# Graph-biased attention block with RMS norms, SiLU feed-forward and layer norm

A Trainium2 kernel in raw Bass, and a series of changes to it. Each change is traced through the code, then its result is given.

The kernel works through the batch in blocks of two graphs, 512 tokens or four tiles of 128, with block 0 and the last block peeled off around a two-block loop on each engine. SP issues the loads and stores. The tensor engine multiplies in three passes over operands held as a float32r high half and a low remainder, which the scalar, vector and gpsimd engines produce. Attention runs as 16 head-and-graph steps, with the projections of later pairs and of the next block's first pair spread over them by `PARTS`, and the final norms of each block but the last run during the following block. Nothing but explicit semaphores orders the engines, most of them as running counts per block, and PSUM banks and several SBUF tiles are reused under those counts.

## The inputs

The reference program's inputs, by name, type and shape:

~~~text
x: float32 [32, 256, 384]
adj: float32 [32, 256, 256]
L0_gnn_wq: float32 [384, 384]
L0_gnn_bq: float32 [384]
L0_gnn_wk: float32 [384, 384]
L0_gnn_bk: float32 [384]
L0_gnn_wv: float32 [384, 384]
L0_gnn_bv: float32 [384]
L0_gnn_wo: float32 [384, 384]
L0_gnn_bo: float32 [384]
L0_gnn_w1: float32 [384, 1536]
L0_gnn_b1: float32 [1536]
L0_gnn_w2: float32 [1536, 384]
L0_gnn_b2: float32 [384]
L0_gnn_alpha1: float32 [384]
L0_gnn_gamma1: float32 [384]
L0_gnn_alpha2: float32 [384]
L0_gnn_gamma2: float32 [384]
~~~

## The kernel

This version passes the check below. Parts that the changes do not touch are left out, as marked.

~~~python
from contextlib import ExitStack
import concourse.bass as bass
from concourse import mybir
F32 = mybir.dt.float32
F32R = mybir.dt.float32r
ALU = mybir.AluOpType
ACT = mybir.ActivationFunctionType
P = 128
RMS_EPS = 1e-6
LN_EPS = 1e-5
def resnorm_kernel(nc, x, x_t, adj, wq, bq, wk, bk, wv, bv, wo, bo, w1, b1, w2, b2,
                   alpha1, gamma1, alpha2, gamma2, out):
    B, N, D = x.shape
    F = w1.shape[1]
    H = 8
    DH = D // H
    NPAIR = H // 2
    PW = 64 + DH
    KT = D // P
    FT = F // P
    BPB = 2
    TB = BPB * N
    NT = TB // P
    QT = N // P
    NBLK = B // BPB
    STEPS = H * BPB
    T_LAG, C_LAG = 3, 4
    LAST = STEPS + C_LAG
    TAIL = 14
    SLOTS = T_LAG + 1
    SCALE = float(DH) ** -0.5
    QK0, VP, QKP = 2, NT, 2 * (NPAIR - 1)
    PROJ = QK0 + VP + QKP
    PARTS = (3, 3, 1, 2, 1, 2, 1, 2, 1, 2, 1, 1, 1, 1, 1, 1)
    assert sum(PARTS) == NPAIR * 2 * KT
    assert N == 256 and D == 384 and B % BPB == 0 and PROJ % 2 == 0
    xf = x.rearrange("b n d -> (b n) d")
    outf = out.rearrange("b n d -> (b n) d")
    adj_v = adj.rearrange("b (t p) k -> p (b t) k", p=P)
    with ExitStack() as ctx:
        cursor = [nc.sbuf_base + (-nc.sbuf_base) % 64]
        def put(name, shape, dt=F32, at=None):
            size = 4
            for n in shape[1:]:
                size *= n
            if at is None:
                at = cursor[0]
                cursor[0] += size + (-size) % 32
            return nc.alloc_sbuf_tensor_at(name, shape, dt, offset=at)
        def sem(name):
            return ctx.enter_context(nc.semaphore(name))
# ... lines 52 to 60 left out
        g1c, hb1 = put("g1c", [P, KT]), put("hb1", [P, FT])
        mhalf = put("mhalf", [P, 1])
        nmax, rsum, rrec = [put(n, [P, STEPS * QT]) for n in ("nmax", "rsum", "rrec")]
        ss1, ms1, r1 = [put(n, [P, NT]) for n in ("ss1", "ms1", "r1")]
        ss2, ms2, r2 = [put(n, [P, NT]) for n in ("ss2", "ms2", "r2")]
        sw, nmean, sv, msv, rstd = [put(n, [P, NT]) for n in ("sw", "nmean", "sv", "msv", "rstd")]
        v_h, v_l = put("v_h", [P, NT, D], F32R), put("v_l", [P, NT, D], F32R)
        nadj = put("nadj", [P, NT, N])
        xt_h, xt_l, xt_raw = [], [], []
        for n in range(2):
            xt_h.append(put(f"xt_h{n}", [P, KT, TB], F32R))
            xt_raw.append(put(f"xt_raw{n}", [P, KT, TB], at=cursor[0]))
            xt_l.append(put(f"xt_l{n}", [P, KT, TB], F32R))
        over_x1 = cursor[0]
        x1 = put("x1", [P, NT, D])
        xg = put("xg", [P, 2, D])
        junk = put("junk", [P, D])
        qh0, ql0, kh0, kl0 = [put(n, [P, TB], F32R) for n in ("qh0", "ql0", "kh0", "kl0")]
        over_ctx = cursor[0]
        ctx_h, ctx_l = put("ctx_h", [P, NPAIR, TB], F32R), put("ctx_l", [P, NPAIR, TB], F32R)
        g_h = put("g_h", [P, 4, TB], F32R, at=over_ctx)
        g_l = put("g_l", [P, 4, TB], F32R, at=over_ctx + 4 * TB * 4)
        over_att = cursor[0]
        qh1, ql1, kh1, kl1 = [put(n, [P, TB], F32R) for n in ("qh1", "ql1", "kh1", "kl1")]
        prob = put("prob", [P, SLOTS, QT * N])
# ... lines 86 to 91 left out
        EARLY = 3
        LATE = 2 * D
# ... lines 94 to 97 left out
        psum = ctx.enter_context(nc.psum_tensor("psum", [P, 8, 512], F32))
        PROJ_BANK, SCORE_BANK, PT_BANK, CTX_BANK = (0, 1), (2, 3), (4, 5), (6, 7)
        WO_BANK = (2, 3, 4, 5)
        X1T_BANK = (6, 7, 2)
        F1_BANK = (3, 2)
        F2_BANK = (4, 5, 6, 7)
        WO_CHUNKS, W1_CHUNKS, W2_CHUNKS = NPAIR // 2, KT * (F // LATE), FT // 2
        NCHUNK = EARLY + WO_CHUNKS + W1_CHUNKS + W2_CHUNKS
        w_in = [sem(f"w_in{n}") for n in range(NCHUNK)]
        const_in = sem("const_in")
        xt_in = [sem(f"xt_in{k}") for k in range(KT)]
        adj_in = sem("adj_in")
        x_in = [sem(f"x_in{t}") for t in range(NT)]
        xg_in = [sem(f"xg_in{t}") for t in range(2)]
        out_dma = [sem(f"out_dma{t}") for t in range(NT)]
        dve_past, pool_past = sem("dve_past"), sem("pool_past")
        zero_done = sem("zero_done")
        const_done = sem("const_done")
        ident_done = sem("ident_done")
        first_hi, first_lo = [sem(f"first_hi{k}") for k in range(KT)], [sem(f"first_lo{k}") for k in range(KT)]
        wh_done = sem("wh_done")
        wl_done = sem("wl_done")
        proj_done = sem("proj_done")
        sc_done = sem("sc_done")
        pt_done = sem("pt_done")
        av_done = sem("av_done")
        wo_done = sem("wo_done")
        x1t_done = sem("x1t_done")
        f1_done = sem("f1_done")
        f2_step = sem("f2_step")
        f2_done = sem("f2_done")
        proj_h = sem("proj_h")
# ... lines 130 to 165 left out
        rstd_done = sem("rstd_done")
        def since(eng, semaphore, count):
            if not (isinstance(count, int) and count <= 0):
                eng.wait_ge(semaphore, count)
        def parts_at(s):
            if s >= STEPS:
                return []
            n = sum(PARTS[:s])
            return [(1 + m // (2 * KT), m // KT % 2, m % KT) for m in range(n, n + PARTS[s])]
        def projected_before(s):
            return [(p, which) for p, which, k in parts_at(s - 1) if k == KT - 1] if s > 0 else []
        chunks = [("wq", 0), ("wk", 0), ("wv", 0)] + [("wo", n) for n in range(WO_CHUNKS)] \
            + [("w1", n) for n in range(W1_CHUNKS)] + [("w2", n) for n in range(W2_CHUNKS)]
        WO_WHOLE = EARLY + WO_CHUNKS
        W1_WHOLE = [WO_WHOLE + (k + 1) * (F // LATE) for k in range(KT)]
        W2_WHOLE = [W1_WHOLE[-1] + n + 1 for n in range(W2_CHUNKS)]
        def stage_of(c):
            return stage[c if c < EARLY else EARLY + (c - EARLY) % 2]
        def chunk_at(s):
            c = EARLY + s - 1
            return c if s >= 1 and c < NCHUNK else None
        def chunk_parts(c):
            name, n = chunks[c]
            s = stage_of(c)
            if name in ("wq", "wk"):
                h, l = (wq_h, wq_l) if name == "wq" else (wk_h, wk_l)
                parts = []
                for a in range(2):
                    src = s[:, 0:KT * D].rearrange("p (r a d) -> p r a d", a=2, d=DH)[:, :, a, :]
                    dst = [w[:, :, :].rearrange("p k (r c) -> p (k r) c", r=NPAIR)[:, :, 64 * a:64 * a + DH]
                           for w in (h, l)]
                    parts.append((src, *dst))
                return parts
            if name == "wv":
                return [(s[:, 0:KT * D].rearrange("p (k n) -> p k n", k=KT), wv_h[:, :, :], wv_l[:, :, :])]
            if name == "wo":
                v = s[:, :].rearrange("p (r n) -> p r n", r=2)
                return [(v[0:PW], wo_h[0:PW, 2 * n:2 * n + 2, :], wo_l[0:PW, 2 * n:2 * n + 2, :])]
            if name == "w1":
                k, m = divmod(n * LATE, F)
                return [(s[:, :], w1_h[:, k, m:m + LATE], w1_l[:, k, m:m + LATE])]
            v = s[:, :].rearrange("p (g n) -> p g n", g=2)
            return [(v, w2_h[:, 2 * n:2 * n + 2, :], w2_l[:, 2 * n:2 * n + 2, :])]
        pair_biases = [(bq, nbq), (bk, bkc), (bv, bvc)]
        NCONST = 2 * len(pair_biases) + 2 + 6
        block = ctx.enter_context(nc.Block())
        @block.sync
        def _(sp):
            def load_chunk(c):
                name, n = chunks[c]
                s = stage_of(c)
                if c >= EARLY + 2:
                    sp.wait_ge(wl_done, c - 1)
                if name in ("wq", "wk", "wv"):
                    w = {"wq": wq, "wk": wk, "wv": wv}[name]
                    sp.dma_start(s[:, 0:KT * D].rearrange("p (k n) -> p k n", k=KT),
                                 w.rearrange("(k p) n -> p k n", p=P)).then_inc(w_in[c], 16)
                elif name == "wo":
                    v = s[:, :].rearrange("p (r n) -> p r n", r=2)
                    src = wo.rearrange("(r a d) n -> a d r n", r=NPAIR, a=2)
                    for a in range(2):
                        sp.dma_start(v[64 * a:64 * a + DH], src[a, :, 2 * n:2 * n + 2, :]).then_inc(w_in[c], 16)
                elif name == "w1":
                    k, m = divmod(n * LATE, F)
                    sp.dma_start(s[:, :], w1[k * P:(k + 1) * P, m:m + LATE]).then_inc(w_in[c], 16)
                else:
                    sp.dma_start(s[:, :].rearrange("p (g n) -> p g n", g=2),
                                 w2[2 * n * P:2 * (n + 1) * P, :].rearrange("(g p) n -> p g n", p=P)
                                 ).then_inc(w_in[c], 16)
            def load_xt(i, odd, k):
                sp.dma_start(xt_raw[odd][:, k, :], x_t[k * P:(k + 1) * P, bass.ds(i * TB, TB)])\
                    .then_inc(xt_in[k], 16)
            def load_adj(i):
                sp.dma_start(nadj[:, :, :], adj_v[:, bass.ds(i * NT, NT), :]).then_inc(adj_in, 16)
            def load_x(dst, i, t, arrived):
                sp.dma_start(dst, xf[bass.ds(i * TB + t * P, P), :]).then_inc(arrived, 16)
            def loads_and_stores(i, odd, tail=True, more=True):
                if more:
                    sp.wait_ge(proj_done, i * PROJ if tail else QK0)
                    for k in range(KT):
                        if tail:
                            sp.wait_ge(xt_done, (i - 1) * KT + k + 1)
                        load_xt(i + 1, 1 - odd, k)
                if tail:
                    j = i - 1
                    for t in range(2):
                        sp.wait_ge(w_done, j * NT + t + 1)
                        load_x(xg[:, t, :], j, t + 2, xg_in[t])
                    for t in range(NT):
                        sp.wait_ge(out_done, j * NT + t + 1)
                        sp.dma_start(outf[bass.ds(j * TB + t * P, P), :], x1[:, t, :]).then_inc(out_dma[t], 16)
                else:
                    for c in range(EARLY, NCHUNK):
                        load_chunk(c)
                    sp.wait_ge(wl_done, NCHUNK)
                for t in range(NT):
                    since(sp, out_dma[t], i * 16)
                    load_x(x1[:, t, :], i, t, x_in[t])
                if more:
                    sp.wait_ge(max_done, i * (STEPS * QT) + STEPS * QT)
                    load_adj(i + 1)
                for t in range(2):
                    since(sp, w_done, i * NT - NT + t + 3)
                    load_x(xg[:, t, :], i, t, xg_in[t])
            for k in range(KT):
                load_xt(0, 0, k)
                if k == 0:
                    load_chunk(0)
            load_chunk(1)
            load_chunk(2)
            sp.wait_ge(zero_done, 1)
            for dram, tile in pair_biases:
                src = dram.rearrange("(r a d) -> a d r", r=NPAIR, a=2)
                for a in range(2):
                    sp.dma_start(tile[64 * a:64 * a + DH, :], src[a], allow_slow_non_contiguous=True).then_inc(const_in, 16)
            sp.dma_start(g1c[:, :], gamma1.rearrange("(k p) -> p k", p=P), allow_slow_non_contiguous=True).then_inc(const_in, 16)
            sp.dma_start(hb1[:, :], b1.rearrange("(f p) -> p f", p=P), allow_slow_non_contiguous=True).then_inc(const_in, 16)
            for tile, dram in ((bo_bc, bo), (gb2_bc, gamma1), (a1_bc, alpha1), (a2_bc, alpha2),
                               (g2_bc, gamma2), (junk, b2)):
                sp.dma_start(tile[:, :], dram.partition_broadcast(P)).then_inc(const_in, 16)
            load_adj(0)
            loads_and_stores(0, 0, tail=False)
# ... lines 288 to 292 left out
            for t in range(2):
                sp.wait_ge(w_done, j * NT + t + 1)
                load_x(xg[:, t, :], j, t + 2, xg_in[t])
            for t in range(NT):
                sp.wait_ge(out_done, j * NT + t + 1)
                sp.dma_start(outf[j * TB + t * P:j * TB + (t + 1) * P, :], x1[:, t, :]).then_inc(out_dma[t], 16)
            for t in range(NT):
                sp.wait_ge(out_dma[t], 16 * NBLK)
        @block.gpsimd
        def _(pool):
            def split_xt(i, odd, k):
                pool.wait_ge(xt_in[k], i * 16 + 16)
                pool.sem_inc(pool_past, 1)
                raw, high, low = xt_raw[odd][:, k, :], xt_h[odd][:, k, :], xt_l[odd][:, k, :]
                pool.tensor_scalar(high, raw, 1.0, 0.0, ALU.mult, ALU.add).then_inc(xt_hi, 1)
                pool.wait_ge(xt_hi, (i - 1) * KT + k + 1)
                pool.tensor_tensor(low, raw, high.bitcast(F32), ALU.subtract).then_inc(xt_done, 1)
            def first_split(k):
                pool.wait_ge(xt_in[k], 16)
                pool.tensor_scalar(xt_h[0][:, k, :], xt_raw[0][:, k, :], 1.0, 0.0, ALU.mult, ALU.add)\
                    .then_inc(first_hi[k], 1)
                pool.wait_ge(first_hi[k], 1)
                pool.tensor_tensor(xt_l[0][:, k, :], xt_raw[0][:, k, :], xt_h[0][:, k, :].bitcast(F32), ALU.subtract)\
                    .then_inc(first_lo[k], 1)
            def negate_adj(i):
                pool.wait_ge(adj_in, i * 16 + 16)
                pool.sem_inc(pool_past, 1)
                pool.tensor_scalar(nadj[:, :, :], nadj[:, :, :], -1.0, 0.0, ALU.mult, ALU.add).then_inc(nadj_done, 1)
            def normalise(i, s):
                pool.wait_ge(rec_done, i * STEPS + s + 1)
                pool.sem_inc(pool_past, 1)
                for q in range(QT):
                    c = s * QT + q
                    last = pool.tensor_scalar(prob[:, s % SLOTS, q * N:(q + 1) * N], prob[:, s % SLOTS, q * N:(q + 1) * N],
                                              rrec[:, c:c + 1], 0.0, ALU.mult, ALU.add)
                last.then_inc(prob_done, 1)
            def add_bo(i, t):
                pool.wait_ge(x_in[t], i * 16 + 16)
                pool.tensor_tensor(x1[:, t, :], x1[:, t, :], bo_bc[:, :], ALU.add).then_inc(x_done, 1)
            def add_xg(j, t):
                pool.wait_ge(xg_in[t % 2], j * 32 + 16 * (t // 2) + 16)
                pool.tensor_tensor(xg[:, t % 2, :], xg[:, t % 2, :], g2_bc[:, :], ALU.add).then_inc(xg_done, 1)
            def rsqrt_mean(sums, mean, root, t, eps, mean_done, root_done, count):
                pool.sem_inc(pool_past, 1)
                pool.tensor_scalar(mean[:, t:t + 1], sums[:, t:t + 1], 1.0 / D, eps, ALU.mult, ALU.add)\
                    .then_inc(mean_done, 1)
                pool.wait_ge(mean_done, count)
                pool.tensor_tensor(root[:, t:t + 1], mean[:, t:t + 1], mhalf[:, 0:1], ALU.pow).then_inc(root_done, 1)
            def norm1_root(i, t):
                pool.wait_ge(sq1_done, i * NT + t + 1)
                rsqrt_mean(ss1, ms1, r1, t, RMS_EPS, ms1_done, r1_done, i * NT + t + 1)
            def add_b2(i, t):
                pool.wait_ge(x1t_done, i * KT + KT)
                pool.tensor_tensor(x1[:, t, :], x1[:, t, :], gb2_bc[:, :], ALU.add).then_inc(x1b_done, 1)
            def norm2_root(j, t):
                pool.wait_ge(sq2_done, j * NT + t + 1)
                rsqrt_mean(ss2, ms2, r2, t, RMS_EPS, ms2_done, r2_done, j * NT + t + 1)
            def layer_mean(j, t):
                pool.wait_ge(w_done, j * NT + t + 1)
                pool.sem_inc(pool_past, 1)
                pool.tensor_scalar(nmean[:, t:t + 1], sw[:, t:t + 1], -1.0 / D, 0.0, ALU.mult, ALU.add)\
                    .then_inc(nmean_done, 1)
            def layer_root(j, t):
                pool.wait_ge(var_done, j * NT + t + 1)
                rsqrt_mean(sv, msv, rstd, t, LN_EPS, msv_done, rstd_done, j * NT + t + 1)
            def tail_step(j, s):
                if s == 0:
                    for t in range(NT):
                        norm2_root(j, t)
                for t in range(NT):
                    if s == (2, 3, 6, 7)[t]:
                        layer_mean(j, t)
                    if s == (5, 6, 9, 10)[t]:
                        layer_root(j, t)
                if s in (4, 5):
                    add_xg(j, s - 2)
            def work(i, odd, tail=True, more=True):
                for s in range(STEPS):
                    if tail:
# ... lines 372 to 379 left out
                for t in range(NT):
                    add_b2(i, t)
                if more:
                    negate_adj(i + 1)
                for t in range(2):
                    add_xg(i, t)
            pool.memset(mhalf[:, :], -0.5)
            pool.memset(ident[:, :], 0.0).then_inc(ident_done, 1)
            pool.wait_ge(ident_done, 1)
            pool.affine_select(out=ident[:, :], in_=ident[:, :], compare_op=ALU.not_equal, fill=1.0, base=0,
                               pattern=[[-1, P]], channel_multiplier=1).then_inc(ident_done, 1)
            first_split(0)
            first_split(2)
            pool.wait_ge(const_in, 16 * NCONST)
            pool.tensor_scalar(nbq[:, :], nbq[:, :], -SCALE, 0.0, ALU.mult, ALU.add)
            pool.tensor_scalar(hb1[:, :], hb1[:, :], 0.5, 0.0, ALU.mult, ALU.add)
            pool.tensor_tensor(gb2_bc[:, :], gb2_bc[:, :], junk[:, :], ALU.add).then_inc(const_done, 1)
            negate_adj(0)
            work(0, 0, tail=False)
            with pool.Fori(1, NBLK - 2, 2) as i:
                work(i, 1)
                work(i + 1, 0)
# ... lines 402 to 405 left out
        def _(act):
            def weights_high(c):
                act.wait_ge(w_in[c], 32 if chunks[c][0] == "wo" else 16)
                for staged, high, _ in chunk_parts(c):
                    last = act.activation(high, staged, ACT.Copy, scale=-SCALE if c == 0 else 1.0)
                last.then_inc(wh_done, 1)
            def proj_high(n, bank, dst, bias=None):
                act.wait_ge(proj_done, n + 1)
                src = psum[0:dst.shape[0], bank, 0:dst.shape[1]]
                if bias is None:
                    act.activation(dst, src, ACT.Copy).then_inc(proj_h, 1)
                else:
                    act.activation(dst, src, ACT.Identity, bias=bias).then_inc(proj_h, 1)
            def qk_high(i, p, which):
                n = i * PROJ + (which if p == 0 else QK0 + VP + 2 * (p - 1) + which)
                since(act, sc_done, i * STEPS + 4 * (p - 1))
                proj_high(n, PROJ_BANK[which], (qh, kh)[which][p % 2][0:PW, :], (nbq, bkc)[which][0:PW, p:p + 1])
            def v_high(i, t):
                since(act, av_done, i * STEPS)
                proj_high(i * PROJ + QK0 + t, PROJ_BANK[t % 2], v_h[:, t, :])
            def exponentials(i, s):
                for q in range(QT):
                    c = s * QT + q
                    act.wait_ge(max_done, i * (STEPS * QT) + c + 1)
                    part = prob[:, s % SLOTS, q * N:(q + 1) * N]
                    act.activation(part, part, ACT.Exp, bias=nmax[:, c:c + 1], scale=-1.0,
                                   accum_out=rsum[:, c:c + 1]).then_inc(exp_done, 1)
            def pt_high(i, s):
                act.wait_ge(pt_done, i * STEPS + s + 1)
                since(act, av_done, i * STEPS + s - 1)
                act.activation(pt_h[:, s % 2, :], psum[:, PT_BANK[s % 2], :], ACT.Copy).then_inc(pt_hi, 1)
            def ctx_high(i, hd):
                p, a = hd // 2, hd % 2
                m = 64 if a == 0 else DH
                act.wait_ge(av_done, i * STEPS + 2 * hd + 2)
                act.activation(ctx_h[64 * a:64 * a + m, p, :], psum[0:m, CTX_BANK[hd % 2], :], ACT.Identity,
                               bias=bvc[64 * a:64 * a + m, p:p + 1]).then_inc(ctx_hi, 1)
            def square1(i, t):
                act.wait_ge(t1_done, i * NT + t + 1)
                act.activation(psum[:, WO_BANK[t], 0:D], x1[:, t, :], ACT.Square,
                               accum_out=ss1[:, t:t + 1]).then_inc(sq1_done, 1)
            def x1t_high(i, k):
                act.wait_ge(x1t_done, i * KT + k + 1)
                act.activation(x1t_h[:, k, :], psum[:, X1T_BANK[k], :], ACT.Identity,
                               bias=g1c[:, k:k + 1]).then_inc(x1t_hi, 1)
            def silu_terms(i, f):
                act.wait_ge(f1_done, i * FT + f + 1)
                if f >= 2:
                    act.wait_ge(g_lo, i * FT + f - 1)
                src = psum[:, F1_BANK[f % 2], :]
                act.activation(tnh[:, f % 2, :], src, ACT.Tanh, bias=hb1[:, f:f + 1], scale=0.5)
                act.activation(sil[:, f % 2, :], src, ACT.Identity, bias=hb1[:, f:f + 1], scale=0.5)\
                    .then_inc(tz_done, 1)
            def hidden_high(i, f):
                act.wait_ge(g_done, i * FT + f + 1)
                if f >= 4:
                    act.wait_ge(f2_step, i * 8 + f - 3)
                act.activation(g_h[:, f % 4, :], sil[:, f % 2, :], ACT.Copy).then_inc(g_hi, 1)
            def square2(j, t):
                act.wait_ge(z_done, j * NT + t + 1)
                act.activation(psum[:, F2_BANK[t], 0:D], x1[:, t, :], ACT.Square,
                               accum_out=ss2[:, t:t + 1]).then_inc(sq2_done, 1)
            def variance(j, t):
                act.wait_ge(nmean_done, j * NT + t + 1)
                since(act, var_done, j * NT + t)
                act.activation(junk[:, :], x1[:, t, :], ACT.Square, bias=nmean[:, t:t + 1],
                               accum_out=sv[:, t:t + 1]).then_inc(var_done, 1)
            def tail_step(j, s):
                if s == 0:
                    for t in range(NT):
                        square2(j, t)
                for t in range(NT):
                    if s == (6, 7, 10, 11)[t]:
                        variance(j, t)
            def work(i, odd, tail=True, more=True):
                for s in range(LAST + 1):
                    if tail:
                        tail_step(i - 1, s)
                    for p, which in projected_before(s):
                        if p < NPAIR:
                            qk_high(i, p, which)
                        elif more:
                            qk_high(i + 1, 0, which)
                    if s >= C_LAG + 2 and (s - C_LAG) % 2 == 0:
                        ctx_high(i, (s - C_LAG - 2) // 2)
                    if T_LAG <= s < STEPS + T_LAG:
                        pt_high(i, s - T_LAG)
                    if s < STEPS:
                        exponentials(i, s)
                    if not tail and chunk_at(s) is not None:
                        weights_high(chunk_at(s))
                if more:
                    v_high(i + 1, 0)
                for t in range(NT):
                    square1(i, t)
                if more:
                    v_high(i + 1, 1)
                for k in range(KT):
                    x1t_high(i, k)
                if more:
                    for t in range(2, NT):
                        v_high(i + 1, t)
                for f in range(FT):
                    silu_terms(i, f)
                    hidden_high(i, f)
            act.wait_ge(ident_done, 1)
            act.activation(r1[:, 0:1], mhalf[:, 0:1], ACT.Exp)
            act.wait_ge(zero_done, 1)
            for c in range(EARLY):
                weights_high(c)
                if c == 0:
                    act.wait_ge(xt_in[1], 16)
                    act.activation(xt_h[0][:, 1, :], xt_raw[0][:, 1, :], ACT.Copy).then_inc(first_hi[1], 1)
            act.wait_ge(const_done, 1)
            for which in range(2):
                qk_high(0, 0, which)
            for t in range(NT):
                v_high(0, t)
            work(0, 0, tail=False)
            with act.Fori(1, NBLK - 2, 2) as i:
                work(i, 1)
                work(i + 1, 0)
# ... lines 528 to 531 left out
        def _(dve):
            def low(dst, src, bias, high, done):
                if bias is None:
                    dve.tensor_tensor(dst, src, high.bitcast(F32), ALU.subtract).then_inc(done, 1)
                else:
                    dve.scalar_tensor_tensor(out=dst, in0=src, scalar=bias, in1=high.bitcast(F32),
                                             op0=ALU.add, op1=ALU.subtract).then_inc(done, 1)
            def weights_low(c):
                dve.wait_ge(wh_done, c + 1)
                for staged, high, lo in chunk_parts(c):
                    if c == 0:
                        last = dve.scalar_tensor_tensor(out=lo, in0=staged, scalar=-SCALE, in1=high.bitcast(F32),
                                                        op0=ALU.mult, op1=ALU.subtract)
                    else:
                        last = dve.tensor_tensor(lo, staged, high.bitcast(F32), ALU.subtract)
                last.then_inc(wl_done, 1)
            def qk_low(i, p, which):
                n = i * PROJ + (which if p == 0 else QK0 + VP + 2 * (p - 1) + which)
                dve.wait_ge(proj_h, n + 1)
                low((ql, kl)[which][p % 2][0:PW, :], psum[0:PW, PROJ_BANK[which], :],
                    (nbq, bkc)[which][0:PW, p:p + 1], (qh, kh)[which][p % 2][0:PW, :], proj_l)
            def v_low(i, t):
                dve.wait_ge(proj_h, i * PROJ + QK0 + t + 1)
                low(v_l[:, t, :], psum[:, PROJ_BANK[t % 2], 0:D], None, v_h[:, t, :], proj_l)
            def maxima(i, s):
# ... lines 557 to 568 left out
            def reciprocals(i, s):
                dve.wait_ge(exp_done, i * (STEPS * QT) + (s + 1) * QT)
                dve.reciprocal(rrec[:, s * QT:(s + 1) * QT], rsum[:, s * QT:(s + 1) * QT]).then_inc(rec_done, 1)
            def pt_low(i, s):
                dve.wait_ge(pt_hi, i * STEPS + s + 1)
                low(pt_l[:, s % 2, :], psum[:, PT_BANK[s % 2], :], None, pt_h[:, s % 2, :], pt_lo)
            def ctx_low(i, hd):
                p, a = hd // 2, hd % 2
                m = 64 if a == 0 else DH
                dve.wait_ge(ctx_hi, i * H + hd + 1)
                low(ctx_l[64 * a:64 * a + m, p, :], psum[0:m, CTX_BANK[hd % 2], :],
                    bvc[64 * a:64 * a + m, p:p + 1], ctx_h[64 * a:64 * a + m, p, :], ctx_lo)
            def residual1(i, t):
                dve.wait_ge(wo_done, i * NT + t + 1)
                dve.wait_ge(x_done, i * NT + t + 1)
                dve.tensor_tensor(x1[:, t, :], psum[:, WO_BANK[t], 0:D], x1[:, t, :], ALU.add).then_inc(t1_done, 1)
            def norm1(i, t):
                dve.wait_ge(r1_done, i * NT + t + 1)
                dve.scalar_tensor_tensor(out=x1[:, t, :], in0=x1[:, t, :], scalar=r1[:, t:t + 1], in1=a1_bc[:, :],
                                         op0=ALU.mult, op1=ALU.mult).then_inc(x1_done, 1)
            def x1t_low(i, k):
                dve.wait_ge(x1t_hi, i * KT + k + 1)
                low(x1t_l[:, k, :], psum[:, X1T_BANK[k], :], g1c[:, k:k + 1], x1t_h[:, k, :], x1t_lo)
            def hidden(i, f):
                dve.wait_ge(tz_done, i * FT + f + 1)
                dve.scalar_tensor_tensor(out=sil[:, f % 2, :], in0=tnh[:, f % 2, :], scalar=1.0, in1=sil[:, f % 2, :],
                                         op0=ALU.add, op1=ALU.mult).then_inc(g_done, 1)
                dve.wait_ge(g_hi, i * FT + f + 1)
                low(g_l[:, f % 4, :], sil[:, f % 2, :], None, g_h[:, f % 4, :], g_lo)
            def residual2(j, t):
                dve.wait_ge(f2_done, j * NT + t + 1)
                dve.wait_ge(x1b_done, j * NT + t + 1)
                dve.tensor_tensor(x1[:, t, :], psum[:, F2_BANK[t], 0:D], x1[:, t, :], ALU.add).then_inc(z_done, 1)
            def times_alpha2(j, t):
                dve.wait_ge(sq2_done, j * NT + t + 1)
                dve.tensor_tensor(x1[:, t, :], x1[:, t, :], a2_bc[:, :], ALU.mult).then_inc(za_done, 1)
            def residual3(j, t):
                dve.wait_ge(za_done, j * NT + t + 1)
                dve.wait_ge(r2_done, j * NT + t + 1)
                dve.wait_ge(xg_done, j * NT + t + 1)
                dve.scalar_tensor_tensor(out=x1[:, t, :], in0=x1[:, t, :], scalar=r2[:, t:t + 1],
                                         in1=xg[:, t % 2, :], op0=ALU.mult, op1=ALU.add,
                                         accum_out=sw[:, t:t + 1]).then_inc(w_done, 1)
            def layer_norm(j, t):
                dve.wait_ge(rstd_done, j * NT + t + 1)
                dve.tensor_scalar(x1[:, t, :], x1[:, t, :], nmean[:, t:t + 1], rstd[:, t:t + 1],
                                  ALU.add, ALU.mult).then_inc(out_done, 1)
            def tail_step(j, s):
                if s in (1, 2):
                    times_alpha2(j, 2 * s - 2)
                    times_alpha2(j, 2 * s - 1)
                for t in range(NT):
                    if s == (3, 4, 7, 8)[t]:
                        residual3(j, t)
                    if s == (8, 9, 12, 13)[t]:
                        layer_norm(j, t)
            def work(i, odd, tail=True, more=True):
                for s in range(LAST + 1):
                    if tail and s == 0:
# ... lines 628 to 667 left out
            for w in (wq_h, wq_l, wk_h, wk_l):
                gaps = w[:, :, :].rearrange("p k (r c) -> p (k r) c", r=NPAIR)[:, :, DH:64]
                last = dve.memset(gaps.bitcast(F32), 0.0)
            for s in stage[EARLY:]:
                last = dve.memset(s[32:64, :], 0.0)
            last.then_inc(zero_done, 1)
            for c in range(EARLY):
                weights_low(c)
                if c == 0:
                    dve.wait_ge(first_hi[1], 1)
                    low(xt_l[0][:, 1, :], xt_raw[0][:, 1, :], None, xt_h[0][:, 1, :], first_lo[1])
            for which in range(2):
                qk_low(0, 0, which)
            for t in range(NT):
                v_low(0, t)
            work(0, 0, tail=False)
            with dve.Fori(1, NBLK - 2, 2) as i:
                work(i, 1)
                work(i + 1, 0)
            work(NBLK - 1, 1, more=False)
            for t in range(NT):
                residual2(NBLK - 1, t)
            for s in range(1, TAIL):
                tail_step(NBLK - 1, s)
        @block.tensor
        def _(pe):
            def three(o, ah, al, bh, bl, start=True, stop=True):
                pe.matmul(o, ah, bh, start=start, stop=False)
                pe.matmul(o, ah, bl, start=False, stop=False)
                return pe.matmul(o, al, bh, start=False, stop=stop)
            def qk_part(i, odd, p, which, k, first=False):
                n = i * PROJ + (which if p == 0 else QK0 + VP + 2 * (p - 1) + which)
                if k == 0:
                    since(pe, proj_l, n - 1)
                if p == 0 and first:
                    pe.wait_ge(first_lo[k], 1)
                elif p == 0:
                    pe.wait_ge(xt_done, (i - 1) * KT + k + 1)
                wh, wl = ((wq_h, wq_l), (wk_h, wk_l))[which]
                cols = slice(p * PW, (p + 1) * PW)
                last = three(psum[0:PW, PROJ_BANK[which], :], wh[:, k, cols], wl[:, k, cols],
                             xt_h[odd][:, k, :], xt_l[odd][:, k, :], start=(k == 0), stop=(k == KT - 1))
                if k == KT - 1:
                    last.then_inc(proj_done, 1)
            def v_tile(i, odd, t):
                n = i * PROJ + QK0 + t
                since(pe, proj_l, n - 1)
                tok = slice(t * P, (t + 1) * P)
                for k in range(KT):
                    last = three(psum[:, PROJ_BANK[t % 2], 0:D], xt_h[odd][:, k, tok], xt_l[odd][:, k, tok],
                                 wv_h[:, k, :], wv_l[:, k, :], start=(k == 0), stop=(k == KT - 1))
                last.then_inc(proj_done, 1)
            def scores(i, s):
                p, a, b = s // 4, s // 2 % 2, s % 2
                if s % 4 == 0:
                    pe.wait_ge(proj_l, i * PROJ + (2 if p == 0 else QK0 + VP + 2 * p))
                if s >= 2:
                    pe.wait_ge(max_done, i * (STEPS * QT) + (s - 1) * QT)
# ... lines 726 to 734 left out
            def transposes(i, s):
                pe.wait_ge(prob_done, i * STEPS + s + 1)
                if s >= 2:
                    pe.wait_ge(pt_lo, i * STEPS + s - 1)
                else:
                    since(pe, sq2_done, i * NT - NT + s + 1)
                for kt in range(QT):
                    for q in range(QT):
                        last = pe.transpose(psum[:, PT_BANK[s % 2], kt * N + q * P:kt * N + (q + 1) * P],
                                            prob[:, s % SLOTS, q * N + kt * P:q * N + (kt + 1) * P], ident[:, :])
                last.then_inc(pt_done, 1)
            def context(i, s):
                hd, b = s // 2, s % 2
                m = 64 if hd % 2 == 0 else DH
                if s == 0:
                    pe.wait_ge(proj_l, i * PROJ + QK0 + VP)
                if b == 0:
                    if hd >= 2:
# ... lines 753 to 763 left out
            def out_proj(i, t, pairs):
# ... lines 765 to 770 left out
                for p in pairs:
                    if t == 0:
                        pe.wait_ge(ctx_lo, i * H + 2 * (p + 1))
                        pe.wait_ge(wl_done, WO_WHOLE)
                    last = three(psum[:, WO_BANK[t], 0:D], ctx_h[0:PW, p, tok], ctx_l[0:PW, p, tok],
                                 wo_h[0:PW, p, :], wo_l[0:PW, p, :], start=(p == 0), stop=(p == NPAIR - 1))
                if pairs[-1] == NPAIR - 1:
                    last.then_inc(wo_done, 1)
            def x1_transposes(i, t):
                pe.wait_ge(x1_done, i * NT + t + 1)
                if t == 0:
                    pe.wait_ge(sq1_done, i * NT + 1)
                for k in range(KT):
                    last = pe.transpose(psum[:, X1T_BANK[k], t * P:(t + 1) * P],
                                        x1[:, t, k * P:(k + 1) * P], ident[:, :])
                    if t == NT - 1:
                        last.then_inc(x1t_done, 1)
            def ff1(i, f):
# ... lines 789 to 793 left out
                for k in range(KT):
                    if f == 0:
                        pe.wait_ge(x1t_lo, i * KT + k + 1)
                        pe.wait_ge(wl_done, W1_WHOLE[k])
                    last = three(psum[:, F1_BANK[f % 2], :], w1_h[:, k, fs], w1_l[:, k, fs],
                                 x1t_h[:, k, :], x1t_l[:, k, :], start=(k == 0), stop=(k == KT - 1))
                last.then_inc(f1_done, 1)
            def ff2(i, f):
                pe.wait_ge(g_lo, i * FT + f + 1)
                if f % 2 == 0:
                    pe.wait_ge(wl_done, W2_WHOLE[f // 2])
                for t in range(NT):
                    tok = slice(t * P, (t + 1) * P)
                    last = three(psum[:, F2_BANK[t], 0:D], g_h[:, f % 4, tok], g_l[:, f % 4, tok],
                                 w2_h[:, f, :], w2_l[:, f, :], start=(f == 0), stop=(f == FT - 1))
                    if f == FT - 1:
                        last.then_inc(f2_done, 1)
                if f < 8:
                    last.then_inc(f2_step, 1)
            def work(i, odd, more=True):
                for s in range(STEPS + C_LAG):
                    if s < STEPS:
# ... lines 816 to 843 left out
                for f in range(FT + 2):
                    if f < FT:
                        ff1(i, f)
                    if f >= 2:
                        ff2(i, f - 2)
            pe.wait_ge(ident_done, 2)
            for which in range(2):
                pe.wait_ge(wl_done, which + 1)
                for k in range(KT):
                    qk_part(0, 0, 0, which, k, first=True)
            pe.wait_ge(wl_done, 3)
            for t in range(NT):
                v_tile(0, 0, t)
            work(0, 0)
            with pe.Fori(1, NBLK - 2, 2) as i:
                work(i, 1)
                work(i + 1, 0)
            work(NBLK - 1, 1, more=False)
_INS = ["x", "x_t", "adj"] + ["L0_gnn_" + n for n in (
    "wq", "bq", "wk", "bk", "wv", "bv", "wo", "bo", "w1", "b1", "w2", "b2", "alpha1", "gamma1", "alpha2", "gamma2")]
def kernel(**inputs):
# ... lines 865 to 873 left out
    for name in _INS:
        a = _np.ascontiguousarray(data[name])
        arrays[f"in_{name}_dram"] = a
        args.append(nc.dram_tensor(f"in_{name}_dram", a.shape, _mybir.dt.from_np(a.dtype), kind="ExternalInput").ap())
    out = nc.dram_tensor("out_0_dram", x.shape, _mybir.dt.from_np(x.dtype), kind="ExternalOutput").ap()
# ... lines 879 to 882 left out
~~~

## The check

Each version is built for the chip and then run in the instruction-level simulator with its race detector on. The run must end, and the outputs must be finite and agree with the reference within bounds. A version can fail by a data race (a PSUM bank conflict among them), a semaphore race, a deadlock, NaN or inf, wrong values, a read of memory that it has not written, or a refusal by the build. The simulator fills memory that was never written with NaN and refuses most reads of bytes that still belong to an earlier tile.

## Change 1, to the kernel above

~~~diff
--- before.py
+++ after.py
@@ -117,6 +117,8 @@
         first_hi, first_lo = [sem(f"first_hi{k}") for k in range(KT)], [sem(f"first_lo{k}") for k in range(KT)]
         wh_done = sem("wh_done")
         wl_done = sem("wl_done")
+        pool_w_hi = sem("pool_w_hi")
+        pool_w_lo = sem("pool_w_lo")
         proj_done = sem("proj_done")
         sc_done = sem("sc_done")
         pt_done = sem("pt_done")
@@ -176,9 +178,19 @@
             return [(p, which) for p, which, k in parts_at(s - 1) if k == KT - 1] if s > 0 else []
         chunks = [("wq", 0), ("wk", 0), ("wv", 0)] + [("wo", n) for n in range(WO_CHUNKS)] \
             + [("w1", n) for n in range(W1_CHUNKS)] + [("w2", n) for n in range(W2_CHUNKS)]
-        WO_WHOLE = EARLY + WO_CHUNKS
+        WO_WHOLE = EARLY + WO_CHUNKS - 1
         W1_WHOLE = [WO_WHOLE + (k + 1) * (F // LATE) for k in range(KT)]
         W2_WHOLE = [W1_WHOLE[-1] + n + 1 for n in range(W2_CHUNKS)]
+        def splits(c):
+            late = c - EARLY + 1
+            return (c + 1, 0) if late <= 0 else (EARLY + (late + 1) // 2, late // 2)
+        def arrivals(c):
+            return 32 if chunks[c][0] == "wo" else 16
+        def wait_split(eng, c):
+            by_dve, by_pool = splits(c)
+            eng.wait_ge(wl_done, by_dve)
+            if by_pool > 0:
+                eng.wait_ge(pool_w_lo, by_pool)
         def stage_of(c):
             return stage[c if c < EARLY else EARLY + (c - EARLY) % 2]
         def chunk_at(s):
@@ -207,7 +219,7 @@
             v = s[:, :].rearrange("p (g n) -> p g n", g=2)
             return [(v, w2_h[:, 2 * n:2 * n + 2, :], w2_l[:, 2 * n:2 * n + 2, :])]
         pair_biases = [(bq, nbq), (bk, bkc), (bv, bvc)]
-        NCONST = 2 * len(pair_biases) + 2 + 6
+        NCONST = 2 + 2 + 6
         block = ctx.enter_context(nc.Block())
         @block.sync
         def _(sp):
~~~

The change adds `pool_w_hi`, `pool_w_lo` and the helpers `splits`, `arrivals` and `wait_split`, lowers `WO_WHOLE` by one, and sets `NCONST` to 2 + 2 + 6. Two things are to be checked: whether `const_in` at `16 * NCONST` means every constant that gpsimd then reads has landed, and whether `wl_done` at `WO_WHOLE`, `W1_WHOLE` and `W2_WHOLE` covers each weight chunk the matmuls read.

After `sp.wait_ge(zero_done, 1)` SP issues fourteen DMAs that each add 16 to `const_in`: six for `pair_biases`, two for `g1c` and `hb1`, and six broadcasts ending with `junk`, 224 in all. gpsimd waits for `16 * NCONST`, now 160, and then reads `nbq`, `hb1`, `gb2_bc` and `junk`. Ten transfers meet that wait. The Trainium skill's page "DMA: Bandwidth & Descriptors" states that completion is not FIFO per issuing engine, so the first ten can supply the 160, or the last ten, with four still in flight. Even in issue order the first ten stop at `gb2_bc`, while `junk` is the fourteenth. One count stands for different sets of landed constants: a race on `const_in`.

`WO_WHOLE` is now 3 + 2 - 1 = 4. `pe.wait_ge(wl_done, WO_WHOLE)` therefore covers chunk 3, pairs 0 and 1, and not chunk 4, pairs 2 and 3. `W1_WHOLE` and `W2_WHOLE` drop by one with it. These lowered counts are waited for in `out_proj`, `ff1` and `ff2`, inside `work`; gpsimd's wait stands in the prologue ahead of `const_done`, so it is met first.

Verdict: it fails with a semaphore race.

Result: the version failed with a semaphore race.

~~~text
SemaphoreRace: Pool (I-487) waits for semaphore $117 const_in >= 160, which can be met by SP (I-133) (incremented it to 16), SP (I-134) (incremented it to 32), SP (I-135) (incremented it to 48), SP (I-136) (incremented it to 64), SP (I-137) (incremented it to 80), SP (I-138) (incremented it to 96), SP (I-139) (incremented it to 112), SP (I-140) (incremented it to 128), SP (I-141) (incremented it to 144), SP (I-142) (incremented it to 160) and also by SP (I-137) (incremented it to 80), SP (I-138) (incremented it to 96), SP (I-139) (incremented it to 112), SP (I-140) (incremented it to 128), SP (I-141) (incremented it to 144), SP (I-142) (incremented it to 160), SP (I-143) (incremented it to 176), SP (I-144) (incremented it to 192), SP (I-145) (incremented it to 208), SP (I-146) (incremented it to 224): on hardware the wait may pass after either.
~~~

## Change 2, to the kernel above

~~~diff
--- before.py
+++ after.py
@@ -114,7 +114,7 @@
         zero_done = sem("zero_done")
         const_done = sem("const_done")
         ident_done = sem("ident_done")
-        first_hi, first_lo = [sem(f"first_hi{k}") for k in range(KT)], [sem(f"first_lo{k}") for k in range(KT)]
+        xt1_hi, xt1_lo = sem("xt1_hi"), sem("xt1_lo")
         wh_done = sem("wh_done")
         wl_done = sem("wl_done")
         proj_done = sem("proj_done")
@@ -241,10 +241,9 @@
                 sp.dma_start(dst, xf[bass.ds(i * TB + t * P, P), :]).then_inc(arrived, 16)
             def loads_and_stores(i, odd, tail=True, more=True):
                 if more:
-                    sp.wait_ge(proj_done, i * PROJ if tail else QK0)
+                    since(sp, proj_done, i * PROJ)
                     for k in range(KT):
-                        if tail:
-                            sp.wait_ge(xt_done, (i - 1) * KT + k + 1)
+                        sp.wait_ge(xt_done, i * KT + k + 1)
                         load_xt(i + 1, 1 - odd, k)
                 if tail:
                     j = i - 1
@@ -305,15 +304,8 @@
                 pool.sem_inc(pool_past, 1)
                 raw, high, low = xt_raw[odd][:, k, :], xt_h[odd][:, k, :], xt_l[odd][:, k, :]
                 pool.tensor_scalar(high, raw, 1.0, 0.0, ALU.mult, ALU.add).then_inc(xt_hi, 1)
-                pool.wait_ge(xt_hi, (i - 1) * KT + k + 1)
+                pool.wait_ge(xt_hi, i * KT + k + 1)
                 pool.tensor_tensor(low, raw, high.bitcast(F32), ALU.subtract).then_inc(xt_done, 1)
-            def first_split(k):
-                pool.wait_ge(xt_in[k], 16)
-                pool.tensor_scalar(xt_h[0][:, k, :], xt_raw[0][:, k, :], 1.0, 0.0, ALU.mult, ALU.add)\
-                    .then_inc(first_hi[k], 1)
-                pool.wait_ge(first_hi[k], 1)
-                pool.tensor_tensor(xt_l[0][:, k, :], xt_raw[0][:, k, :], xt_h[0][:, k, :].bitcast(F32), ALU.subtract)\
-                    .then_inc(first_lo[k], 1)
             def negate_adj(i):
                 pool.wait_ge(adj_in, i * 16 + 16)
                 pool.sem_inc(pool_past, 1)
@@ -388,8 +380,11 @@
             pool.wait_ge(ident_done, 1)
             pool.affine_select(out=ident[:, :], in_=ident[:, :], compare_op=ALU.not_equal, fill=1.0, base=0,
                                pattern=[[-1, P]], channel_multiplier=1).then_inc(ident_done, 1)
-            first_split(0)
-            first_split(2)
+            split_xt(0, 0, 0)
+            pool.wait_ge(xt1_lo, 1)
+            pool.sem_inc(xt_hi, 1)
+            pool.sem_inc(xt_done, 1)
+            split_xt(0, 0, 2)
             pool.wait_ge(const_in, 16 * NCONST)
             pool.tensor_scalar(nbq[:, :], nbq[:, :], -SCALE, 0.0, ALU.mult, ALU.add)
             pool.tensor_scalar(hb1[:, :], hb1[:, :], 0.5, 0.0, ALU.mult, ALU.add)
@@ -515,7 +510,7 @@
                 weights_high(c)
                 if c == 0:
                     act.wait_ge(xt_in[1], 16)
-                    act.activation(xt_h[0][:, 1, :], xt_raw[0][:, 1, :], ACT.Copy).then_inc(first_hi[1], 1)
+                    act.activation(xt_h[0][:, 1, :], xt_raw[0][:, 1, :], ACT.Copy).then_inc(xt1_hi, 1)
             act.wait_ge(const_done, 1)
             for which in range(2):
                 qk_high(0, 0, which)
@@ -674,8 +669,8 @@
             for c in range(EARLY):
                 weights_low(c)
                 if c == 0:
-                    dve.wait_ge(first_hi[1], 1)
-                    low(xt_l[0][:, 1, :], xt_raw[0][:, 1, :], None, xt_h[0][:, 1, :], first_lo[1])
+                    dve.wait_ge(xt1_hi, 1)
+                    low(xt_l[0][:, 1, :], xt_raw[0][:, 1, :], None, xt_h[0][:, 1, :], xt1_lo)
             for which in range(2):
                 qk_low(0, 0, which)
             for t in range(NT):
@@ -695,14 +690,12 @@
                 pe.matmul(o, ah, bh, start=start, stop=False)
                 pe.matmul(o, ah, bl, start=False, stop=False)
                 return pe.matmul(o, al, bh, start=False, stop=stop)
-            def qk_part(i, odd, p, which, k, first=False):
+            def qk_part(i, odd, p, which, k):
                 n = i * PROJ + (which if p == 0 else QK0 + VP + 2 * (p - 1) + which)
                 if k == 0:
                     since(pe, proj_l, n - 1)
-                if p == 0 and first:
-                    pe.wait_ge(first_lo[k], 1)
-                elif p == 0:
-                    pe.wait_ge(xt_done, (i - 1) * KT + k + 1)
+                if p == 0:
+                    pe.wait_ge(xt_done, i * KT + k + 1)
                 wh, wl = ((wq_h, wq_l), (wk_h, wk_l))[which]
                 cols = slice(p * PW, (p + 1) * PW)
                 last = three(psum[0:PW, PROJ_BANK[which], :], wh[:, k, cols], wl[:, k, cols],
@@ -850,7 +843,7 @@
             for which in range(2):
                 pe.wait_ge(wl_done, which + 1)
                 for k in range(KT):
-                    qk_part(0, 0, 0, which, k, first=True)
+                    qk_part(0, 0, 0, which, k)
             pe.wait_ge(wl_done, 3)
             for t in range(NT):
                 v_tile(0, 0, t)
~~~

The change drops `first_split`, counts block 0's token splits in `xt_hi` and `xt_done`, with gpsimd adding slice 1's counts by `sem_inc`, and shifts the waits accordingly. Two things are to be checked: whether each `xt_done` count in block 0 implies that the matching `xt_l[0]` slice is written, and whether SP's new waits protect `xt_raw` and `xt_in` when `load_xt` reuses them.

Three increments build block 0's `xt_done`: the subtraction in `split_xt(0, 0, 0)`, `pool.sem_inc(xt_done, 1)` for slice 1, and the subtraction for slice 2. `qk_part` waits for 1 before it reads `xt_l[0][:, 0, :]`. Ahead of the `sem_inc`, gpsimd waits for `xt1_lo`, which vector raises after slice 1; that says nothing of gpsimd's own subtraction of slice 0. The Trainium skill's page "PSUM — Partial Sum Buffer" states that semaphore ops run on the sequencer and can fire while an earlier engine instruction is in flight.

So the subtraction is dispatched, vector raises `xt1_lo`, and the `sem_inc` takes `xt_done` from 0 to 1. The tensor engine's wait for 1 passes while slice 0 still holds raw tokens, since `xt_raw` and `xt_l` share an address. That wait has two possible producers, which is a semaphore race.

SP's load writes the other buffer. `proj_done` at `i * PROJ`, 12 per block, covers block i - 1's readers, and each `xt_in[k]` wait precedes its slice's `xt_done` increment, in gpsimd's program or, for slice 1 of block 0, in the scalar engine's ahead of `xt1_hi`. The reuse is covered; the ambiguous count decides.

Verdict: it fails with a semaphore race.

Result: the version failed with a semaphore race.

~~~text
SemaphoreRace: Pool (I-487) increments semaphore 175:xt_done from 1 to 2 and is not ordered after PE (I-4423)'s wait for it >= 1, which can be met by Pool (I-484) (incremented it to 1) and also by this update: on hardware the wait may pass after either.
~~~

## Change 3, to the kernel above

~~~diff
--- before.py
+++ after.py
@@ -495,11 +495,10 @@
                     if not tail and chunk_at(s) is not None:
                         weights_high(chunk_at(s))
                 if more:
-                    v_high(i + 1, 0)
+                    for t in range(2):
+                        v_high(i + 1, t)
                 for t in range(NT):
                     square1(i, t)
-                if more:
-                    v_high(i + 1, 1)
                 for k in range(KT):
                     x1t_high(i, k)
                 if more:
@@ -508,14 +507,9 @@
                 for f in range(FT):
                     silu_terms(i, f)
                     hidden_high(i, f)
-            act.wait_ge(ident_done, 1)
-            act.activation(r1[:, 0:1], mhalf[:, 0:1], ACT.Exp)
             act.wait_ge(zero_done, 1)
             for c in range(EARLY):
                 weights_high(c)
-                if c == 0:
-                    act.wait_ge(xt_in[1], 16)
-                    act.activation(xt_h[0][:, 1, :], xt_raw[0][:, 1, :], ACT.Copy).then_inc(first_hi[1], 1)
             act.wait_ge(const_done, 1)
             for which in range(2):
                 qk_high(0, 0, which)
~~~

The change moves `v_high(i + 1, 1)` ahead of the `square1` calls and removes from the scalar engine's prologue an `Exp` activation and the copy into `xt_h[0][:, 1, :]`. Two things are to be checked: whether the tensor engine finishes v tile 1 without needing a later `square1`, and whether `xt_h[0][:, 1, :]` is written and `first_hi[1]` raised before vector consumes them.

`v_tile` carries one wait, `since(pe, proj_l, n - 1)`, and the moved `v_high(i + 1, 1)` sits in the scalar engine's `work`. The scalar engine enters `work` only after its prologue has passed `qk_high` and `v_high` for block 0, so the prologue comes first. The removed `Exp` raises no semaphore.

The removed copy wrote `xt_h[0][:, 1, :]` and raised `first_hi[1]`. The other producer of a `first_hi` is `first_split`, and gpsimd calls `first_split(0)` and `first_split(2)`, never with 1. Vector still runs `dve.wait_ge(first_hi[1], 1)` after `weights_low(0)`, against a semaphore that stays 0.

From there the stall spreads. Vector never issues the `low` that raises `first_lo[1]`. The tensor engine finishes slice 0 of the first projection and stops at `pe.wait_ge(first_lo[k], 1)` for k = 1, so `proj_done` stays 0. The scalar engine stops in `qk_high(0, 0, 0)`, which needs `proj_done` at 1, and SP stops at `sp.wait_ge(proj_done, QK0)`, which needs 2. Nothing left to run can raise `first_hi[1]`.

Verdict: it deadlocks.

Result: the version deadlocked.

~~~text
DeadlockException: Deadlock detected!
simulate(): machine quiescent with 39 timeline(s) still parked — deadlock:
  core 0 I-1345: parked on SemWait { wait: SyncWait { sync_type: semaphore, id: 145, ant_name: Some("proj_done"), wait_mode: sem_ge_imm, wait_value: Some(1), wait_reg: None }, receive_overhead_ns: 8 }
  core 0 I-1347: parked on DeviceAcquire { device: Engine { engine: Activation, component: WAIT_STAGE }, role: OTHER, parts: DeviceParts { mask: 65535, mode: 0 } }
  core 0 I-1349: parked on DeviceAcquire { device: Engine { engine: Activation, component: WAIT_STAGE }, role: OTHER, parts: DeviceParts { mask: 65535, mode: 0 } }
  core 0 I-1351: parked on DeviceAcquire { device: Engine { engine: Activation, component: WAIT_STAGE }, role: OTHER, parts: DeviceParts { mask: 65535, mode: 0 } }
[cut]
~~~

## Change 4, to the kernel above

~~~diff
--- before.py
+++ after.py
@@ -241,10 +241,9 @@
                 sp.dma_start(dst, xf[bass.ds(i * TB + t * P, P), :]).then_inc(arrived, 16)
             def loads_and_stores(i, odd, tail=True, more=True):
                 if more:
-                    sp.wait_ge(proj_done, i * PROJ if tail else QK0)
+                    since(sp, proj_done, i * PROJ)
                     for k in range(KT):
-                        if tail:
-                            sp.wait_ge(xt_done, (i - 1) * KT + k + 1)
+                        sp.wait_ge(xt_done, i * KT + k + 1)
                         load_xt(i + 1, 1 - odd, k)
                 if tail:
                     j = i - 1
~~~

The change makes SP wait in `loads_and_stores` for `proj_done` at `i * PROJ` and, in every block, for `xt_done` at `i * KT + k + 1` before `load_xt(i + 1, 1 - odd, k)`. Two things are to be checked: whether `xt_done` can reach that count before that load is issued, and whether `xt_raw[1 - odd]` has no pending reader when the load writes it.

Block 0's token slices are split by `first_split(0)`, `first_split(2)` and the scalar and vector pair for slice 1, and they count in `first_lo[k]`. `xt_done` rises only in `split_xt`, and `qk_part` reads it at `(i - 1) * KT + k + 1`, so its first count, 1, belongs to slice 0 of block 1. The new wait `i * KT + k + 1` before `load_xt(i + 1, 1 - odd, k)` is therefore the count of the very slice that load brings in.

At i = 0 `since(sp, proj_done, 0)` does not wait, and SP stops for `xt_done` at 1. gpsimd raises that in `split_xt` for block 1, behind `pool.wait_ge(xt_in[k], i * 16 + 16)`, 32. `xt_in[0]` holds 16 from `load_xt(0, 0, 0)`; the other 16 come from the load behind SP's wait. The circle is closed. `load_chunk(3)` stands behind it too, so the scalar engine stops at `w_in[3]`, 0 of 32.

`xt_raw[1]` is the buffer block 0 does not use, and for later blocks `i * PROJ` covers the projections of block i - 1. That place holds, but no such load is ever issued.

Verdict: it deadlocks.

Result: the version deadlocked.

~~~text
DeadlockException: Deadlock detected!
simulate(): machine quiescent with 18 timeline(s) still parked — deadlock:
  Core 0: ACT waits for SP, SP waits for PL, PL waits for DVE, DVE waits for ACT.
  The program has branches, so an instruction said to be still to come may never run.
  Core 0: ACT is stuck at I-1373 (Activation, kernel.py:409): w_in3 (Sem103) is 0 and must be >= 32. SP I-154 (DMACopy, kernel.py:227) would add 16, but comes 3 instructions after I-149, where SP is stuck; 1 more instruction would add to it.
  Core 0: SP i
~~~

## Change 5, to the kernel above

~~~diff
--- before.py
+++ after.py
@@ -31,7 +31,7 @@
     SCALE = float(DH) ** -0.5
     QK0, VP, QKP = 2, NT, 2 * (NPAIR - 1)
     PROJ = QK0 + VP + QKP
-    PARTS = (3, 3, 1, 2, 1, 2, 1, 2, 1, 2, 1, 1, 1, 1, 1, 1)
+    PARTS = (3, 3, 0, 3, 1, 2, 1, 2, 1, 2, 1, 1, 1, 1, 1, 1)
     assert sum(PARTS) == NPAIR * 2 * KT
     assert N == 256 and D == 384 and B % BPB == 0 and PROJ % 2 == 0
     xf = x.rearrange("b n d -> (b n) d")
@@ -67,10 +67,12 @@
         v_h, v_l = put("v_h", [P, NT, D], F32R), put("v_l", [P, NT, D], F32R)
         nadj = put("nadj", [P, NT, N])
         xt_h, xt_l, xt_raw = [], [], []
+        over_xt0 = cursor[0]
         for n in range(2):
             xt_h.append(put(f"xt_h{n}", [P, KT, TB], F32R))
             xt_raw.append(put(f"xt_raw{n}", [P, KT, TB], at=cursor[0]))
             xt_l.append(put(f"xt_l{n}", [P, KT, TB], F32R))
+        xg_last = put("xg_last", [P, 2, D], at=over_xt0)
         over_x1 = cursor[0]
         x1 = put("x1", [P, NT, D])
         xg = put("xg", [P, 2, D])
@@ -104,6 +106,7 @@
         WO_CHUNKS, W1_CHUNKS, W2_CHUNKS = NPAIR // 2, KT * (F // LATE), FT // 2
         NCHUNK = EARLY + WO_CHUNKS + W1_CHUNKS + W2_CHUNKS
         w_in = [sem(f"w_in{n}") for n in range(NCHUNK)]
+        qk_bias_in = sem("qk_bias_in")
         const_in = sem("const_in")
         xt_in = [sem(f"xt_in{k}") for k in range(KT)]
         adj_in = sem("adj_in")
~~~

The change moves one projection part in `PARTS` from step 2 to step 3, places a tile `xg_last` at the address of `xt_h[0]`, and declares the semaphore `qk_bias_in`. Two things are to be checked: whether the tile's placement leaves the contents of `xt_h[0]` and `xt_l[0]` intact, and whether every pair's projection still completes in the order that `proj_done`, `proj_h` and `proj_l` count.

`put` advances `cursor[0]` only when `at is None`. `xg_last` is placed with `at=over_xt0`, so every later tile keeps its address. It spans 2 * 384 * 4 = 3072 bytes per partition, inside the 3 * 512 * 4 = 6144 of `xt_h[0]`, and `xt_l[0]` starts beyond it. The kernel already overlays tiles this way, `g_h` on `ctx_h`. The diff adds no access to `xg_last` and no wait or increment of `qk_bias_in`, so no byte of `xt_h[0]` or `xt_l[0]` changes.

`PARTS` still sums to 24 over 16 steps. The running totals after steps 1, 2 and 3 were 6, 7 and 9 and are now 6, 6 and 9, so only part 6 moves: pair 2, `which` 0, k 0. It keeps its place ahead of parts 7 and 8. That projection is n = `i * PROJ` + 8; its wait, `proj_l` at n - 1, covers index 6, the previous user of bank 0, and a later issue only eases it.

Part 8, with k = 2, still ends in step 3, so `projected_before(4)` still names it and `projected_before(3)` is still empty. `proj_done`, `proj_h` and `proj_l` count the same projections in the same order.

Verdict: it passes the check.

Result: the version passed the check.
